# Embedding lookups, pairwise feature dot products and a three-layer perceptron

A Trainium2 kernel in raw Bass, and a series of changes to it. Each change is traced through the code, then its result is given.

The kernel takes the batch in groups of 256 samples, each with 27 feature vectors of 128 values: one dense vector, 10 rows from small tables and 16 rows gathered from HBM by gpsimd. The small tables are held in SBUF as a high and a low part, and the tensor engine looks their rows up by multiplying them with the 0/1 `match` tiles that the vector engine builds from `look_ids`. Gathered rows are transposed through `mid_ps`, and scalar copies all features into `turned`, from which the tensor engine forms each sample's dot products. These go through `grams` and the DRAM tensor `scratch`, whose skewed reads fill `pairs`, and three layers then run through the two banks of `layer_banks`, with scalar emptying them. Each engine runs its own program with the groups overlapped, and counted semaphores such as `look_done`, `mid_out`, `layer1_done` and `hidden2_ready` order the shared buffers.

## The inputs

The reference program's inputs, by name, type and shape:

~~~text
r_dense_features: float32 [2048, 128]
ids: int32 [2048, 26]
tbl_0: float32 [12500, 128]
tbl_1: float32 [12500, 128]
tbl_2: float32 [1250, 128]
tbl_3: float32 [125000, 128]
tbl_4: float32 [12500, 128]
tbl_5: float32 [12500, 128]
tbl_6: float32 [1250, 128]
tbl_7: float32 [12500, 128]
tbl_8: float32 [1000, 128]
tbl_9: float32 [1000, 128]
tbl_10: float32 [1000, 128]
tbl_11: float32 [1000, 128]
tbl_12: float32 [12500, 128]
tbl_13: float32 [1250, 128]
tbl_14: float32 [12500, 128]
tbl_15: float32 [1000, 128]
tbl_16: float32 [1000, 128]
tbl_17: float32 [1000, 128]
tbl_18: float32 [1000, 128]
tbl_19: float32 [1000, 128]
tbl_20: float32 [12500, 128]
tbl_21: float32 [12500, 128]
tbl_22: float32 [1250, 128]
tbl_23: float32 [1000, 128]
tbl_24: float32 [1000, 128]
tbl_25: float32 [1000, 128]
W_top1: float32 [607, 512]
b_top1: float32 [512]
W_top2: float32 [512, 256]
b_top2: float32 [256]
W_top3: float32 [256, 1]
~~~

## The kernel

This version passes the check below.

~~~python
import numpy as np
import concourse.bass as bass
from concourse import mybir
from contextlib import ExitStack
P = 128
D = 128
TABLES = 26
FEATURES = TABLES + 1
LOOKED = [8, 9, 10, 11, 15, 16, 17, 18, 19, 23]
GATHERED = [k for k in range(TABLES) if k not in LOOKED]
ORDER = [0] + [1 + k for k in LOOKED] + [1 + k for k in GATHERED]
LOOKS = len(LOOKED)
LOOK_PAIRS = LOOKS // 2
ID_SLOTS = 5
AHEAD = 6
FIRST_GATHERED = 1 + LOOKS
PARTS = 8
UNIT_OF = 4
UNITS = len(GATHERED) // UNIT_OF
N = 256
TILES = N // P
TURNS = TILES * UNITS
ROW = 32
QUADS = P // ROW
IN_QUAD = N // QUADS
STEPS = 4
IN_STEP = IN_QUAD // STEPS
BLOCK = P // QUADS
RAWS = 3
SPREAD = 112
SHIFTS = (FEATURES - 1) // 2
CHUNK_I = 9
CHUNKS = FEATURES // CHUNK_I
CHUNK_ROWS = CHUNK_I * SHIFTS
WIDTH = FEATURES + SHIFTS
BANK = 512
H1 = 512
H2 = 256
L1 = H1 // P
L2 = H2 // P
def build(nc, dense_t, index_t, look_rows_t, tables, w1_dense, w1_pairs, b1, w2, b2, w3, y):
    fp32, fp32r, int32, int16 = mybir.dt.float32, mybir.dt.float32r, mybir.dt.int32, mybir.dt.int16
    ALU = mybir.AluOpType
    ACT = mybir.ActivationFunctionType
    batch = dense_t.shape[1]
    groups = batch // N
    table_rows = tables[LOOKED[0]].shape[0] // PARTS
    assert batch % N == 0 and all(tables[k].shape[0] == table_rows * PARTS for k in LOOKED)
    assert SPREAD < table_rows <= P and LOOKS % 2 == 0 and len(GATHERED) % UNIT_OF == 0 and FEATURES <= ROW
    assert TURNS == 8 and STEPS == 4 and LOOKS == 10 and AHEAD == 6 and groups > 3
    ctx = ExitStack()
    with ctx:
        def sbuf(name, shape, dt=fp32):
            return ctx.enter_context(nc.sbuf_tensor(name, shape, dt))
        def psum(name, shape):
            return ctx.enter_context(nc.psum_tensor(name, shape, fp32))
        def sem(name):
            return ctx.enter_context(nc.semaphore(name))
        table_high = sbuf("table_high", [P, LOOKS, PARTS, D], fp32r)
        table_low = sbuf("table_low", [P, LOOKS, PARTS, D], fp32r)
        match = [sbuf(f"match{b}", [P, PARTS, N], fp32r) for b in range(2)]
        look_ids = [sbuf(f"look_ids{b}", [P, 2, N], int16) for b in range(ID_SLOTS)]
        row_number = sbuf("row_number", [P, PARTS], int32)
        turned = [sbuf(f"turned{b}", [D, N * FEATURES + ROW - FEATURES]) for b in range(2)]
        rows = [sbuf(f"rows{b}", [P, len(GATHERED), D]) for b in range(2)]
        index = sbuf("index", [P, groups * TILES, len(GATHERED)], int32)
        grams = sbuf("grams", [P, FEATURES, IN_QUAD])
        pairs = sbuf("pairs", [P, 2, CHUNKS, N])
        hidden1 = sbuf("hidden1", [P, L1, N])
        hidden2 = sbuf("hidden2", [P, L2, N])
        dense = sbuf("dense", [D, batch])
        w1_dense_sum = sbuf("w1_dense_sum", [D, H1])
        w1_pairs_sb = sbuf("w1_pairs_sb", [P, CHUNKS, H1])
        w2_sb = sbuf("w2_sb", [P, L1, H2])
        w3_sb = sbuf("w3_sb", [P, L2])
        b1_sb = sbuf("b1_sb", [P, L1])
        b2_sb = sbuf("b2_sb", [P, L2])
        identity = sbuf("identity", [P, P])
        y_row = sbuf("y_row", [1, 2, N])
        raw = [place.rearrange("p a b -> p (a b)")[0:table_rows, 0:PARTS * D]
               for place in (grams[:], pairs[:].rearrange("p h c n -> p (h c) n"), hidden1[:])]
        w1_dense_second = hidden2[:].rearrange("p a b -> p (a b)")
        by_sample = [turned[b][:, 0:N * FEATURES].rearrange("d (n f) -> d n f", f=FEATURES) for b in range(2)]
        scratch = nc.dram_tensor("scratch", (QUADS, ROW, WIDTH, IN_QUAD), fp32).ap()
        look_ps = [psum(f"look_ps{b}", [P, 2, N]) for b in range(2)]
        mid_ps = [psum(f"mid_ps{b}", [P, BANK]) for b in range(3)]
        layer_banks = psum("layer_banks", [P, 2, 2, N])
        layer_ps = [layer_banks[:, b] for b in range(2)]
        raw_ps = layer_banks[:].rearrange("p b h n -> p (b h n)")[0:table_rows]
        row_number_ps = psum("row_number_ps", [P, PARTS])
        first_index_in = sem("first_index_in")
        index_in = sem("index_in")
        look_ids_in = [sem(f"look_ids_in{b}") for b in range(ID_SLOTS)]
        raw_in = [sem(f"raw_in{b}") for b in range(RAWS)]
        dense_in = [sem(f"dense_in{g}") for g in range(groups)]
        w1_dense_in = sem("w1_dense_in")
        weights_in = sem("weights_in")
        gathered = [[sem(f"gathered{b}_{u}") for u in range(UNITS)] for b in range(2)]
        zeroed = sem("zeroed")
        identity_made = sem("identity_made")
        row_numbers_made = sem("row_numbers_made")
        row_numbers_copied = sem("row_numbers_copied")
        pads_zeroed = sem("pads_zeroed")
        tables_high = sem("tables_high")
        raw_copied = sem("raw_copied")
        tables_split = sem("tables_split")
        weights_summed = sem("weights_summed")
        match_ready = sem("match_ready")
        look_done = sem("look_done")
        looked = sem("looked")
        dense_put = sem("dense_put")
        turn_done = sem("turn_done")
        gram_done = sem("gram_done")
        mid_out = sem("mid_out")
        scratch_in = sem("scratch_in")
        pairs_in = sem("pairs_in")
        last_chunk_in = sem("last_chunk_in")
        layer1_done = sem("layer1_done")
        hidden1_ready = sem("hidden1_ready")
        layer2_done = sem("layer2_done")
        hidden2_ready = sem("hidden2_ready")
        layer3_done = sem("layer3_done")
        y_copied = sem("y_copied")
        y_stored = [sem(f"y_stored{b}") for b in range(2)]
        SCRATCH_DMAS = 2 * 16
        PAIRS_DMAS = CHUNKS * QUADS * 16
        WEIGHT_DMAS = 5 * 16
        def after(eng, sem, count):
            if count > 0:
                eng.wait_ge(sem, count)
        def look_number(g, r):
            if g == 0:
                return 2 * r if r < AHEAD else AHEAD + r
            if g == 1 and r < AHEAD:
                return 2 * r + 1
            return LOOKS * g + r
        def pair_number(g, q):
            if g == 0:
                return 2 * q if q < AHEAD // 2 else AHEAD // 2 + q
            if g == 1 and q < AHEAD // 2:
                return 2 * q + 1
            return LOOK_PAIRS * g + q
        def pair_end(number):
            if number < AHEAD:
                return look_number(number % 2, number // 2 * 2 + 1) + 1
            return 2 * number + 2
        PERIOD = TURNS + STEPS
        def turn_number(g, k):
            if g == 0:
                return k
            first = TURNS + PERIOD * (g - 1)
            if k >= STEPS and g + 1 == groups:
                return first + (10, 11, 12, 13)[k - STEPS]
            return first + (2 * k + 1 if k < STEPS else k + STEPS)
        def gram_number(g, k):
            first = TURNS + PERIOD * g
            if g + 1 == groups:
                return first - PERIOD + (8, 9, 14, 15)[k]
            return first + 2 * k
        block = ctx.enter_context(nc.Block())
        def load_pairs(eng, g, c, signal):
            for s in range(QUADS):
                first = s * ROW * WIDTH + c * CHUNK_I * (WIDTH + 1) + 1
                skewed = bass.AP(scratch.tensor, first * IN_QUAD,
                                 [[(WIDTH + 1) * IN_QUAD, CHUNK_I], [IN_QUAD, SHIFTS], [1, IN_QUAD]])
                eng.dma_start(pairs[0:CHUNK_ROWS, g % 2, c, s * IN_QUAD:(s + 1) * IN_QUAD], skewed).then_inc(signal, 16)
        @block.sync
        def _(sp):
            def load_look_ids(g, q):
                number = pair_number(g, q)
                b = number % ID_SLOTS
                if number >= ID_SLOTS:
                    sp.wait_ge(match_ready, pair_end(number - ID_SLOTS))
                sp.dma_start(look_ids[b][:].rearrange("p r n -> p (r n)"),
                             look_rows_t[number:number + 1, :].broadcast_to([P, 2 * N])).then_inc(look_ids_in[b], 16)
            def load_raw(r):
                b = r % RAWS
                rows_of = tables[LOOKED[r]].rearrange("(p c) d -> p (c d)", c=PARTS)
                after(sp, tables_split, r - RAWS + 1)
                sp.dma_start(raw[b][0:SPREAD], rows_of[0:SPREAD]).then_inc(raw_in[b], 16)
                sp.dma_start(raw[b][SPREAD:table_rows], rows_of[SPREAD:table_rows]).then_inc(raw_in[b], 16)
            def load_dense(g):
                sp.dma_start(dense[:, g * N:(g + 1) * N], dense_t[:, g * N:(g + 1) * N]).then_inc(dense_in[g], 16)
            def repack(g):
                sp.wait_ge(mid_out, gram_number(g, STEPS - 1) + 1)
                after(sp, pairs_in, PAIRS_DMAS * g)
                flat = scratch.rearrange("s i j x -> (s i) j x")
                sp.dma_start(flat[:, 0:FEATURES], grams[:]).then_inc(scratch_in, 16)
                sp.dma_start(flat[:, FEATURES:WIDTH], grams[:, 0:SHIFTS]).then_inc(scratch_in, 16)
                sp.wait_ge(scratch_in, SCRATCH_DMAS * (g + 1))
                after(sp, layer1_done, 2 * (g - 1))
                for c in range(CHUNKS if g + 1 < groups else CHUNKS - 1):
                    load_pairs(sp, g, c, pairs_in)
            def store_y(g):
                sp.wait_ge(y_copied, g + 1)
                sp.dma_start(y[:, g * N:(g + 1) * N], y_row[:, g % 2, :]).then_inc(y_stored[g % 2], 16)
            load_raw(0)
            load_look_ids(0, 0)
            load_look_ids(1, 0)
            load_raw(1)
            load_raw(2)
            load_look_ids(0, 1)
            load_look_ids(1, 1)
            load_look_ids(0, 2)
            load_raw(3)
            load_raw(4)
            load_look_ids(1, 2)
            load_look_ids(0, 3)
            load_raw(5)
            load_raw(6)
            load_look_ids(0, 4)
            load_raw(7)
            load_look_ids(1, 3)
            load_raw(8)
            load_look_ids(1, 4)
            load_raw(9)
            load_dense(0)
            sp.wait_ge(gram_done, 1)
            load_dense(1)
            load_look_ids(2, 0)
            sp.wait_ge(look_done, look_number(1, 6) + 1)
            sp.dma_start(w1_dense_sum[:], w1_dense[:, 0, :]).then_inc(w1_dense_in, 16)
            load_look_ids(2, 1)
            sp.wait_ge(look_done, look_number(1, 7) + 1)
            sp.dma_start(w1_dense_second, w1_dense[:, 1, :]).then_inc(w1_dense_in, 16)
            load_look_ids(2, 2)
            sp.wait_ge(look_done, look_number(1, 8) + 1)
            sp.dma_start(w1_pairs_sb[0:CHUNK_ROWS], w1_pairs).then_inc(weights_in, 16)
            sp.dma_start(b1_sb[:], b1).then_inc(weights_in, 16)
            sp.wait_ge(look_done, look_number(1, 9) + 1)
            sp.dma_start(w2_sb[:], w2).then_inc(weights_in, 16)
            sp.dma_start(b2_sb[:], b2).then_inc(weights_in, 16)
            sp.dma_start(w3_sb[:], w3).then_inc(weights_in, 16)
            for g in range(1, groups):
                if g + 1 < groups:
                    load_dense(g + 1)
                    load_look_ids(g + 1, 3)
                repack(g - 1)
                if g + 1 < groups:
                    load_look_ids(g + 1, 4)
                if g >= 2 and g + 1 < groups:
                    store_y(g - 2)
                if g + 2 < groups:
                    for q in range(AHEAD // 2):
                        load_look_ids(g + 2, q)
            repack(groups - 1)
            store_y(groups - 3)
            store_y(groups - 2)
            store_y(groups - 1)
            for b in range(2):
                sp.wait_ge(y_stored[b], 16 * (groups // 2))
        @block.gpsimd
        def _(pool):
            nc.gpsimd.iota(row_number[:], pattern=[[1, PARTS]], base=0,
                           channel_multiplier=PARTS).then_inc(row_numbers_made, 1)
            nc.gpsimd.memset(identity[:], 0.0).then_inc(zeroed, 1)
            pool.wait_ge(zeroed, 1)
            nc.gpsimd.affine_select(out=identity[:], in_=identity[:], compare_op=ALU.not_equal, fill=1.0,
                                    base=0, pattern=[[-1, P]], channel_multiplier=1).then_inc(identity_made, 1)
            pool.wait_ge(first_index_in, 16)
            for j in range(groups * TILES):
                if j == 1:
                    pool.wait_ge(index_in, 16)
                for u in range(UNITS):
                    after(pool, turn_done, UNITS * (j - 2) + u + 1)
                    for n in range(UNIT_OF):
                        at = u * UNIT_OF + n
                        pool.indirect_dma_start(
                            out=rows[j % 2][:, at, :], out_offset=None, in_=tables[GATHERED[at]],
                            in_offset=bass.IndirectOffsetOnAxis(ap=index[:, j, at:at + 1], axis=0),
                        ).then_inc(gathered[j % 2][u], 16)
            pool.wait_ge(scratch_in, SCRATCH_DMAS * groups)
            pool.wait_ge(layer1_done, 2 * (groups - 2))
            load_pairs(pool, groups - 1, CHUNKS - 1, last_chunk_in)
        @block.tensor
        def _(pe):
            def look(g, r):
                number, pair = look_number(g, r), pair_number(g, r // 2)
                if g == 0:
                    pe.wait_ge(tables_split, r + 1)
                after(pe, looked, pair - 1)
                pe.wait_ge(match_ready, number + 1)
                for c in range(PARTS):
                    for part in (table_high, table_low):
                        last = nc.tensor.matmul(look_ps[pair % 2][:, r % 2, :], part[0:table_rows, r, c, :],
                                                match[number % 2][0:table_rows, c, :],
                                                start=(c == 0 and part is table_high),
                                                stop=(c == PARTS - 1 and part is table_low))
                last.then_inc(look_done, 1)
            def turn(g, k):
                j, u = g * TILES + k // UNITS, k % UNITS
                number = turn_number(g, k)
                after(pe, mid_out, number - 2)
                pe.wait_ge(gathered[j % 2][u], 16 * UNIT_OF * (j // 2 + 1))
                for n in range(UNIT_OF):
                    last = nc.tensor.transpose(mid_ps[number % 3][:, n * P:(n + 1) * P],
                                               rows[j % 2][:, u * UNIT_OF + n, :], identity[:])
                last.then_inc(turn_done, 1)
            def gram(g, k):
                number = gram_number(g, k)
                if k == 0:
                    pe.wait_ge(mid_out, turn_number(g, TURNS - 1 if g + 1 < groups else UNITS - 1) + 1)
                    pe.wait_ge(looked, pair_number(g, LOOK_PAIRS - 1) + 1)
                    pe.wait_ge(dense_put, g + 1)
                if k == STEPS // TILES and g + 1 == groups:
                    pe.wait_ge(mid_out, turn_number(g, TURNS - 1) + 1)
                after(pe, mid_out, number - 2)
                for i in range(IN_STEP):
                    for s in range(QUADS):
                        x = k * IN_STEP + i
                        n = (x // BLOCK * P + s * BLOCK + x % BLOCK) * FEATURES
                        last = nc.tensor.matmul(
                            mid_ps[number % 3][s * ROW:(s + 1) * ROW, i * FEATURES:(i + 1) * FEATURES],
                            turned[g % 2][:, n:n + ROW], turned[g % 2][:, n:n + FEATURES], start=True, stop=True)
                last.then_inc(gram_done, 1)
            def layer1(g, o):
                if o == 0 and g + 1 < groups:
                    pe.wait_ge(pairs_in, PAIRS_DMAS * (g + 1))
                if o == 0 and g + 1 == groups:
                    pe.wait_ge(pairs_in, PAIRS_DMAS * (g + 1) - QUADS * 16)
                    pe.wait_ge(last_chunk_in, QUADS * 16)
                if o == 2:
                    after(pe, y_copied, g)
                if o == 0:
                    pe.wait_ge(dense_in[g], 16)
                nc.tensor.matmul(layer_ps[o // 2][:, o % 2, :], w1_dense_sum[:, o * P:(o + 1) * P],
                                 dense[:, g * N:(g + 1) * N], start=True, stop=False)
                for c in range(CHUNKS):
                    last = nc.tensor.matmul(layer_ps[o // 2][:, o % 2, :], w1_pairs_sb[0:CHUNK_ROWS, c, o * P:(o + 1) * P],
                                            pairs[0:CHUNK_ROWS, g % 2, c, :], start=False, stop=(c == CHUNKS - 1))
                if o % 2 == 1:
                    last.then_inc(layer1_done, 1)
            def layer2(g):
                pe.wait_ge(hidden1_ready, L1 * (g + 1))
                for o in range(L2):
                    for c in range(L1):
                        last = nc.tensor.matmul(layer_ps[0][:, o, :], w2_sb[:, c, o * P:(o + 1) * P], hidden1[:, c, :],
                                                start=(c == 0), stop=(c == L1 - 1))
                last.then_inc(layer2_done, 1)
            def layer3(g):
                pe.wait_ge(hidden2_ready, L2 * (g + 1))
                for c in range(L2):
                    last = nc.tensor.matmul(layer_ps[1][0:1, 0, :], w3_sb[:, c:c + 1], hidden2[:, c, :],
                                            start=(c == 0), stop=(c == L2 - 1))
                last.then_inc(layer3_done, 1)
            pe.wait_ge(identity_made, 1)
            pe.wait_ge(pads_zeroed, 2)
            for r in range(AHEAD):
                look(0, r)
                look(1, r)
                if r > 0:
                    turn(0, r - 1)
            look(0, 6)
            turn(0, 5)
            look(0, 7)
            turn(0, 6)
            look(0, 8)
            turn(0, 7)
            look(0, 9)
            for g in range(1, groups - 1):
                if g == 2:
                    pe.wait_ge(weights_summed, 1)
                    pe.wait_ge(weights_in, WEIGHT_DMAS)
                gram(g - 1, 0)
                turn(g, 0)
                look(g, 6)
                if g >= 2:
                    layer1(g - 2, 0)
                    layer1(g - 2, 1)
                gram(g - 1, 1)
                turn(g, 1)
                look(g, 7)
                if g >= 2:
                    layer1(g - 2, 2)
                    layer1(g - 2, 3)
                gram(g - 1, 2)
                turn(g, 2)
                look(g, 8)
                if g >= 2:
                    layer2(g - 2)
                gram(g - 1, 3)
                turn(g, 3)
                look(g, 9)
                if g >= 2:
                    layer3(g - 2)
                turn(g, 4)
                look(g + 1, 0)
                look(g + 1, 1)
                turn(g, 5)
                look(g + 1, 2)
                turn(g, 6)
                look(g + 1, 3)
                turn(g, 7)
                look(g + 1, 4)
                look(g + 1, 5)
            g = groups - 1
            for k in range(STEPS):
                gram(g - 1, k)
                turn(g, k)
                look(g, AHEAD + k)
            layer1(g - 2, 0)
            layer1(g - 2, 1)
            gram(g, 0)
            layer1(g - 2, 2)
            gram(g, 1)
            turn(g, 4)
            turn(g, 5)
            turn(g, 6)
            turn(g, 7)
            layer1(g - 2, 3)
            gram(g, 2)
            layer2(g - 2)
            gram(g, 3)
            layer3(g - 2)
            for g in (groups - 2, groups - 1):
                for o in range(L1):
                    layer1(g, o)
                layer2(g)
                layer3(g)
        @block.vector
        def _(dve):
            def matches(g, r):
                number, pair = look_number(g, r), pair_number(g, r // 2)
                b = pair % ID_SLOTS
                if r % 2 == 0:
                    dve.wait_ge(look_ids_in[b], 16 * (pair // ID_SLOTS + 1))
                after(dve, look_done, number - 1)
                shape = [table_rows, PARTS, N]
                nc.vector.tensor_tensor(
                    match[number % 2][0:table_rows],
                    look_ids[b][0:table_rows, r % 2].unsqueeze(1).broadcast_to(shape),
                    row_number_ps[0:table_rows].unsqueeze(2).broadcast_to(shape),
                    ALU.is_equal).then_inc(match_ready, 1)
            def split_low(r):
                dve.wait_ge(tables_high, r + 1)
                dve.wait_ge(raw_copied, r + 1)
                nc.vector.tensor_tensor(table_low[0:table_rows, r].rearrange("p c d -> p (c d)"), raw_ps,
                                        table_high[0:table_rows, r].bitcast(fp32).rearrange("p c d -> p (c d)"),
                                        ALU.subtract).then_inc(tables_split, 1)
            dve.wait_ge(row_numbers_made, 1)
            nc.vector.tensor_copy(row_number_ps[:], row_number[:]).then_inc(row_numbers_copied, 1)
            for b in range(2):
                nc.vector.memset(turned[b][:, N * FEATURES:], 0.0).then_inc(pads_zeroed, 1)
            dve.wait_ge(row_numbers_copied, 1)
            for r in range(LOOKS):
                matches(0, r)
                split_low(r)
                if r < AHEAD:
                    matches(1, r)
            for r in range(AHEAD, LOOKS):
                matches(1, r)
            dve.wait_ge(w1_dense_in, 2 * 16)
            nc.vector.tensor_tensor(w1_dense_sum[:], w1_dense_sum[:], w1_dense_second, ALU.add).then_inc(weights_summed, 1)
            for g in range(2, groups):
                for r in range(LOOKS):
                    matches(g, r)
        @block.scalar
        def _(act):
            def split_high(r):
                act.wait_ge(raw_in[r % RAWS], 2 * 16 * (r // RAWS + 1))
                nc.scalar.copy(table_high[0:table_rows, r].rearrange("p c d -> p (c d)"),
                               raw[r % RAWS]).then_inc(tables_high, 1)
            def copy_raw(r):
                after(act, tables_split, r)
                nc.scalar.copy(raw_ps, raw[r % RAWS]).then_inc(raw_copied, 1)
            def take_look(g, pair):
                number = pair_number(g, pair)
                act.wait_ge(look_done, pair_end(number))
                nc.scalar.copy(by_sample[g % 2][:, :, 1 + 2 * pair:3 + 2 * pair],
                               look_ps[number % 2][:].rearrange("d f n -> d n f")).then_inc(looked, 1)
            def take_turned(g, k):
                tile, u = k // UNITS, k % UNITS
                act.wait_ge(turn_done, TURNS * g + k + 1)
                first = FIRST_GATHERED + u * UNIT_OF
                nc.scalar.copy(by_sample[g % 2][:, tile * P:(tile + 1) * P, first:first + UNIT_OF],
                               mid_ps[turn_number(g, k) % 3][:].rearrange("d (f x) -> d x f", f=UNIT_OF)).then_inc(mid_out, 1)
            def put_dense(g):
                act.wait_ge(dense_in[g], 16)
                nc.scalar.copy(by_sample[g % 2][:, :, 0].rearrange("d (t s x) -> d s t x", t=TILES, s=QUADS),
                               dense[:, g * N:(g + 1) * N].rearrange("d (s t x) -> d s t x", t=TILES, s=QUADS)).then_inc(
                                   dense_put, 1)
            def take_gram(g, k):
                act.wait_ge(gram_done, STEPS * g + k + 1)
                if k == 0:
                    after(act, scratch_in, SCRATCH_DMAS * g)
                nc.scalar.copy(grams[:, :, k * IN_STEP:(k + 1) * IN_STEP],
                               mid_ps[gram_number(g, k) % 3][:, 0:IN_STEP * FEATURES].rearrange(
                                   "p (x j) -> p j x", j=FEATURES)).then_inc(mid_out, 1)
            def relu1(g, half):
                act.wait_ge(layer1_done, 2 * g + half + 1)
                for o in (2 * half, 2 * half + 1):
                    nc.scalar.activation(hidden1[:, o, :], layer_ps[half][:, o % 2, :], ACT.Relu,
                                         bias=b1_sb[:, o:o + 1]).then_inc(hidden1_ready, 1)
            def relu2(g):
                act.wait_ge(layer2_done, g + 1)
                for o in range(L2):
                    nc.scalar.activation(hidden2[:, o, :], layer_ps[0][:, o, :], ACT.Relu,
                                         bias=b2_sb[:, o:o + 1]).then_inc(hidden2_ready, 1)
            def copy_y(g):
                act.wait_ge(layer3_done, g + 1)
                after(act, y_stored[g % 2], 16 * (g // 2))
                nc.scalar.copy(y_row[:, g % 2, :], layer_ps[1][0:1, 0, :]).then_inc(y_copied, 1)
            nc.scalar.dma_start(index[:, 0], index_t[:, 0:len(GATHERED)]).then_inc(first_index_in, 16)
            nc.scalar.dma_start(index[:, 1:].rearrange("p a b -> p (a b)"),
                                index_t[:, len(GATHERED):]).then_inc(index_in, 16)
            for r in range(RAWS):
                split_high(r)
                if r == 0:
                    copy_raw(0)
            for r in range(AHEAD):
                copy_raw(r + 1)
                if r % 2 == 1:
                    take_look(0, r // 2)
                    take_look(1, r // 2)
                split_high(r + RAWS)
                if r > 0:
                    take_turned(0, r - 1)
            copy_raw(7)
            split_high(9)
            take_turned(0, 5)
            copy_raw(8)
            take_look(0, 3)
            take_turned(0, 6)
            copy_raw(9)
            take_turned(0, 7)
            take_look(0, 4)
            put_dense(0)
            act.wait_ge(tables_split, LOOKS)
            for g in range(1, groups - 1):
                if g == 2:
                    act.wait_ge(weights_summed, 1)
                    act.wait_ge(weights_in, WEIGHT_DMAS)
                take_gram(g - 1, 0)
                take_turned(g, 0)
                if g >= 2:
                    relu1(g - 2, 0)
                take_gram(g - 1, 1)
                take_turned(g, 1)
                take_look(g, 3)
                if g >= 2:
                    relu1(g - 2, 1)
                take_gram(g - 1, 2)
                take_turned(g, 2)
                if g >= 2:
                    relu2(g - 2)
                take_gram(g - 1, 3)
                take_turned(g, 3)
                take_look(g, 4)
                if g >= 2:
                    copy_y(g - 2)
                take_turned(g, 4)
                take_look(g + 1, 0)
                take_turned(g, 5)
                put_dense(g)
                take_turned(g, 6)
                take_look(g + 1, 1)
                take_turned(g, 7)
                take_look(g + 1, 2)
            g = groups - 1
            take_gram(g - 1, 0)
            take_turned(g, 0)
            take_gram(g - 1, 1)
            take_turned(g, 1)
            take_look(g, 3)
            take_gram(g - 1, 2)
            take_turned(g, 2)
            put_dense(g)
            take_gram(g - 1, 3)
            take_turned(g, 3)
            take_look(g, 4)
            relu1(g - 2, 0)
            take_gram(g, 0)
            take_gram(g, 1)
            take_turned(g, 4)
            take_turned(g, 5)
            take_turned(g, 6)
            take_turned(g, 7)
            relu1(g - 2, 1)
            take_gram(g, 2)
            relu2(g - 2)
            take_gram(g, 3)
            copy_y(g - 2)
            for g in (groups - 2, groups - 1):
                for half in range(2):
                    relu1(g, half)
                relu2(g)
                copy_y(g)
def kernel(**inputs):
    import concourse.bacc as bacc
    from concourse.bass_utils import run_bass_kernel_spmd
    a = {name: np.ascontiguousarray(value) for name, value in inputs.items()}
    w1, w2, w3 = a["W_top1"], a["W_top2"], a["W_top3"]
    batch = a["ids"].shape[0]
    groups = batch // N
    n_pairs = FEATURES * (FEATURES - 1) // 2
    w1_dense = np.stack([w1[:D], w1[D + n_pairs:]], axis=1)
    row_of = {}
    for i in range(FEATURES):
        for j in range(i + 1, FEATURES):
            row_of[i, j] = D + len(row_of)
    order = []
    for i in range(FEATURES):
        for s in range(1, SHIFTS + 1):
            one, two = ORDER[i], ORDER[(i + s) % FEATURES]
            order.append(row_of[min(one, two), max(one, two)])
    w1_pairs = w1[order].reshape(CHUNKS, CHUNK_ROWS, H1).transpose(1, 0, 2)
    index = a["ids"][:, GATHERED].reshape(batch // P, P, len(GATHERED)).transpose(1, 0, 2).reshape(P, -1)
    low_halves = np.ascontiguousarray(a["ids"]).view(np.int16).reshape(batch, TABLES, -1)[:, :, 0]
    look_rows = low_halves[:, LOOKED].reshape(groups, N, LOOK_PAIRS, 2).transpose(0, 2, 3, 1)
    opening = look_rows[0:2, 0:AHEAD // 2].transpose(1, 0, 2, 3).reshape(-1, 2 * N)
    look_rows = np.concatenate([opening, look_rows[0, AHEAD // 2:].reshape(-1, 2 * N),
                                look_rows[1, AHEAD // 2:].reshape(-1, 2 * N), look_rows[2:].reshape(-1, 2 * N)])
    dense_t = a["r_dense_features"].reshape(groups, TILES, QUADS, BLOCK, D).transpose(4, 0, 2, 1, 3).reshape(D, batch)
    arrays = {
        "dense_t": dense_t, "index": index, "look_rows": look_rows,
        **{f"table{k}": a[f"tbl_{k}"] for k in range(TABLES)},
        "w1_dense": w1_dense, "w1_pairs": w1_pairs, "b1": a["b_top1"].reshape(L1, P).T,
        "w2": w2.reshape(L1, P, H2).transpose(1, 0, 2), "b2": a["b_top2"].reshape(L2, P).T,
        "w3": w3.reshape(L2, P).T,
    }
    arrays = {name: np.ascontiguousarray(v) for name, v in arrays.items()}
    nc = bacc.Bacc("TRN2", target_bir_lowering=False, num_devices=1, dynamic_dma_scratch_size=4096)
    ap = {name: nc.dram_tensor(f"in_{name}", v.shape, mybir.dt.from_np(v.dtype), kind="ExternalInput").ap()
          for name, v in arrays.items()}
    y = nc.dram_tensor("out_y", (1, batch), mybir.dt.float32, kind="ExternalOutput").ap()
    build(nc, ap["dense_t"], ap["index"], ap["look_rows"], [ap[f"table{k}"] for k in range(TABLES)],
          ap["w1_dense"], ap["w1_pairs"], ap["b1"], ap["w2"], ap["b2"], ap["w3"], y)
    result = run_bass_kernel_spmd(nc, [{f"in_{name}": v for name, v in arrays.items()}], core_ids=[0])
    out = result.results[0]["out_y"].reshape(groups, QUADS, TILES, BLOCK)
    return np.ascontiguousarray(out.transpose(0, 2, 1, 3)).reshape(batch, 1)
~~~

## The check

Each version is built for the chip and then run in the instruction-level simulator with its race detector on. The run must end, and the outputs must be finite and agree with the reference within bounds. A version can fail by a data race (a PSUM bank conflict among them), a semaphore race, a deadlock, NaN or inf, wrong values, a read of memory that it has not written, or a refusal by the build. The simulator fills memory that was never written with NaN and refuses most reads of bytes that still belong to an earlier tile.

## Change 1, to the kernel above

~~~diff
--- before.py
+++ after.py
@@ -194,6 +194,7 @@
             def store_y(g):
                 sp.wait_ge(y_copied, g + 1)
                 sp.dma_start(y[:, g * N:(g + 1) * N], y_row[:, g % 2, :]).then_inc(y_stored[g % 2], 16)
+            sp.dma_start(index[:, 0], index_t[:, 0:len(GATHERED)]).then_inc(first_index_in, 16)
             load_raw(0)
             load_look_ids(0, 0)
             load_look_ids(1, 0)
@@ -500,7 +501,6 @@
                 act.wait_ge(layer3_done, g + 1)
                 after(act, y_stored[g % 2], 16 * (g // 2))
                 nc.scalar.copy(y_row[:, g % 2, :], layer_ps[1][0:1, 0, :]).then_inc(y_copied, 1)
-            nc.scalar.dma_start(index[:, 0], index_t[:, 0:len(GATHERED)]).then_inc(first_index_in, 16)
             nc.scalar.dma_start(index[:, 1:].rearrange("p a b -> p (a b)"),
                                 index_t[:, len(GATHERED):]).then_inc(index_in, 16)
             for r in range(RAWS):
@@ -515,21 +515,18 @@
                 split_high(r + RAWS)
                 if r > 0:
                     take_turned(0, r - 1)
-            copy_raw(7)
             split_high(9)
             take_turned(0, 5)
-            copy_raw(8)
             take_look(0, 3)
             take_turned(0, 6)
-            copy_raw(9)
             take_turned(0, 7)
             take_look(0, 4)
+            act.wait_ge(dense_in, 16)
             put_dense(0)
             act.wait_ge(tables_split, LOOKS)
+            act.wait_ge(weights_summed, 1)
+            act.wait_ge(weights_in, WEIGHT_DMAS)
             for g in range(1, groups - 1):
-                if g == 2:
-                    act.wait_ge(weights_summed, 1)
-                    act.wait_ge(weights_in, WEIGHT_DMAS)
                 take_gram(g - 1, 0)
                 take_turned(g, 0)
                 if g >= 2:
@@ -605,8 +602,7 @@
             order.append(row_of[min(one, two), max(one, two)])
     w1_pairs = w1[order].reshape(CHUNKS, CHUNK_ROWS, H1).transpose(1, 0, 2)
     index = a["ids"][:, GATHERED].reshape(batch // P, P, len(GATHERED)).transpose(1, 0, 2).reshape(P, -1)
-    low_halves = np.ascontiguousarray(a["ids"]).view(np.int16).reshape(batch, TABLES, -1)[:, :, 0]
-    look_rows = low_halves[:, LOOKED].reshape(groups, N, LOOK_PAIRS, 2).transpose(0, 2, 3, 1)
+    look_rows = a["ids"][:, LOOKED].reshape(groups, N, LOOK_PAIRS, 2).transpose(0, 2, 3, 1)
     opening = look_rows[0:2, 0:AHEAD // 2].transpose(1, 0, 2, 3).reshape(-1, 2 * N)
     look_rows = np.concatenate([opening, look_rows[0, AHEAD // 2:].reshape(-1, 2 * N),
                                 look_rows[1, AHEAD // 2:].reshape(-1, 2 * N), look_rows[2:].reshape(-1, 2 * N)])
~~~

The change moves the first index load to sync, removes the last three `copy_raw` calls, adds a `dense_in` wait, hoists the scalar weight waits above the loop, and keeps `look_rows` at the width of `ids`. Two things are to be checked: whether every `raw_copied` count that `split_low` waits for is reached, and whether `dense_in` in `act.wait_ge(dense_in, 16)` is a single semaphore.

Scalar keeps `copy_raw(0)` and `copy_raw(r + 1)` for r = 0 to 5, so `raw_copied` ends at 7, while `split_low(7)` waits for 8. `dense_in` is a list with one semaphore per group, so `act.wait_ge(dense_in, 16)` names no single semaphore. Both are faults: the first can show only in a run, and the second stands in the body under `@block.scalar`.

The body under `@block.sync` comes earlier in `build` and, right after `load_raw(0)`, calls `load_look_ids(0, 0)`. On the host `look_rows` now keeps the type of `a["ids"]`. That type is int32, since a scalar DMA fills the int32 `index` from the same ids. `mybir.dt.from_np(v.dtype)` passes int32 on to the DRAM tensor, while `look_ids` is declared `int16`.

The Trainium skill's "DMA: Bandwidth & Descriptors" states that a cast during a DMA is possible only when GpSimd issues it. `sp.dma_start` would have to cast int32 to int16, so the build stops there, before scalar's body.

Verdict: the build refuses it.

Result: the version was refused by the build.

~~~text
ValueError: only gpsimd can initiate dmas that cast (dtypes that differ, or float32r to float32r), but attempted to cast in_=AP(tensor=DRamTensorHandle(name='in_look_rows', shape=VecI64([40, 512]), dtype=dt.int32, base_partition=0, manual_sbuf_range=None, manual_base_name=None, donated_from=None), offset=0, ap=[[0, 128], [1, 512]], const_val=None, runtime_checks=(), dep_tracking_offset=None) to out=AP(tensor=SBTensorHandle(name='look_ids0', shape=VecI64([128, 2, 256]), dtype=dt.int16, base_partition=0, manual_sbuf_range=None, manual_base_name=None, donated_from=None), offset=0, ap=[[512, 128], [1, 512]], const_val=None, runtime_checks=(), dep_tracking_offset=None)
  line 622, in kernel: build(nc, ap["dense_t"], ap["index"], ap["look_rows"], [ap[f"table{k}"] for k in range(TABLES)],
  line 167, in build: @block.sync
[cut]
~~~

## Change 2, to the kernel above

~~~diff
--- before.py
+++ after.py
@@ -194,6 +194,7 @@
             def store_y(g):
                 sp.wait_ge(y_copied, g + 1)
                 sp.dma_start(y[:, g * N:(g + 1) * N], y_row[:, g % 2, :]).then_inc(y_stored[g % 2], 16)
+            sp.dma_start(index[:, 0], index_t[:, 0:len(GATHERED)]).then_inc(first_index_in, 16)
             load_raw(0)
             load_look_ids(0, 0)
             load_look_ids(1, 0)
@@ -500,7 +501,6 @@
                 act.wait_ge(layer3_done, g + 1)
                 after(act, y_stored[g % 2], 16 * (g // 2))
                 nc.scalar.copy(y_row[:, g % 2, :], layer_ps[1][0:1, 0, :]).then_inc(y_copied, 1)
-            nc.scalar.dma_start(index[:, 0], index_t[:, 0:len(GATHERED)]).then_inc(first_index_in, 16)
             nc.scalar.dma_start(index[:, 1:].rearrange("p a b -> p (a b)"),
                                 index_t[:, len(GATHERED):]).then_inc(index_in, 16)
             for r in range(RAWS):
@@ -516,12 +516,12 @@
                 if r > 0:
                     take_turned(0, r - 1)
             copy_raw(7)
-            split_high(9)
             take_turned(0, 5)
             copy_raw(8)
+            split_high(9)
             take_look(0, 3)
+            copy_raw(9)
             take_turned(0, 6)
-            copy_raw(9)
             take_turned(0, 7)
             take_look(0, 4)
             put_dense(0)
~~~

The change issues the load of `index[:, 0]` from sync instead of scalar, and on scalar moves `split_high(9)` after `copy_raw(8)` and `copy_raw(9)` before `take_turned(0, 6)`. Two things are to be checked: whether `first_index_in` still covers `index[:, 0]` before the first gathers, and whether the waits of `split_high(9)` and `copy_raw(9)` can be met by work that does not depend on later scalar instructions.

Sync now begins with the DMA into `index[:, 0]`, which raises `first_index_in` by 16. Gpsimd waits for `first_index_in` at 16 before the gathers of j = 0, which read only that column, and for `index_in` at `j == 1`. Scalar's DMA fills `index[:, 1:]`, so the two writes are disjoint and need no mutual order. The first gathers are covered.

`split_high(9)` waits for `raw_in[0]` at 128, the sum over tables 0, 3, 6 and 9. `load_raw(9)` needs `tables_split` at 7, which `copy_raw(7)` has already awaited; the id loads ahead of it ask for at most 11 of `match_ready`, and `take_look(1, 2)` has already seen 12 looks.

`copy_raw(9)` needs `tables_split` at 9, from `split_low(8)`. That takes `tables_high` 9 from `split_high(8)`, `raw_copied` 9 from `copy_raw(8)`, and `matches(0, 8)`, which waits for 13 looks, ending with `look(0, 6)`. All the scalar work involved stands earlier. `copy_raw(9)` still follows `split_high(9)`, whose `raw_in[0]` wait covers its read of `raw[0]`.

Verdict: it passes the check.

Result: the version passed the check.

## Change 3, on top of change 2

~~~diff
--- before.py
+++ after.py
@@ -476,7 +476,6 @@
                 nc.scalar.copy(by_sample[g % 2][:, tile * P:(tile + 1) * P, first:first + UNIT_OF],
                                mid_ps[turn_number(g, k) % 3][:].rearrange("d (f x) -> d x f", f=UNIT_OF)).then_inc(mid_out, 1)
             def put_dense(g):
-                act.wait_ge(dense_in[g], 16)
                 nc.scalar.copy(by_sample[g % 2][:, :, 0].rearrange("d (t s x) -> d s t x", t=TILES, s=QUADS),
                                dense[:, g * N:(g + 1) * N].rearrange("d (s t x) -> d s t x", t=TILES, s=QUADS)).then_inc(
                                    dense_put, 1)
@@ -501,14 +500,10 @@
                 act.wait_ge(layer3_done, g + 1)
                 after(act, y_stored[g % 2], 16 * (g // 2))
                 nc.scalar.copy(y_row[:, g % 2, :], layer_ps[1][0:1, 0, :]).then_inc(y_copied, 1)
-            nc.scalar.dma_start(index[:, 1:].rearrange("p a b -> p (a b)"),
-                                index_t[:, len(GATHERED):]).then_inc(index_in, 16)
+            nc.scalar.dma_start(index[:].rearrange("p a b -> p (a b)"), index_t).then_inc(index_in, 16)
             for r in range(RAWS):
                 split_high(r)
-                if r == 0:
-                    copy_raw(0)
             for r in range(AHEAD):
-                copy_raw(r + 1)
                 if r % 2 == 1:
                     take_look(0, r // 2)
                     take_look(1, r // 2)
~~~

The change drops the `dense_in[g]` wait from `put_dense`, loads all of `index` in scalar's one DMA, and removes the `copy_raw` calls for tables 0 to 6. Two things are to be checked: whether the accesses to `index[:, 0]` by the sync load, the scalar load and the first gathers are ordered, and whether `raw_copied` reaches each count that `split_low` waits for.

Sync's first instruction copies `index_t[:, 0:len(GATHERED)]` into `index[:, 0]`, 16 words per partition, and raises `first_index_in`. Scalar's first instruction now copies the whole `index_t` into the whole `index`, those 16 words included, with no wait before it. The DMAs sit on two queues, and only a waited semaphore would order them, so two writes of `index[:, 0]` are unordered. The gathers of j = 0 read that column after `first_index_in` alone. Both copies bring the same words, so either order leaves the same words in that column; the race detector still faults it.

`copy_raw` remains only for tables 7, 8 and 9, while `split_low(0)` waits for `raw_copied` at 1. `copy_raw(7)` stands behind `split_high(3)`, which waits for `raw_in[0]` at 64; `load_raw(3)` waits for `tables_split` at 1, which `split_low(0)` must give. That circle is a second fault, and `put_dense`, now reading `dense` unwaited, lies behind it. The index writes open both programs, so the race is met first.

Verdict: it fails with a data race.

Result: the version failed with a data race.

~~~text
RaceCondition: Single-core race (core 0)
WRITE(index) without proper synchronization with prior op WRITE(index) that updates first_index_in to 16, but this WRITE only waited on first_index_in >= 0. Both are SDMA packets (numbered per (queue, engine) ring, over the whole run, in the order their producers registered them): prior is packets on HWDGE queue of SP (qSPDynamicHW) engines 0,1,2,3,4,5,6,7,8,9,10,11,12,13,14,15 (#0 on engine 0); current is packets on HWDGE queue of Activation (qActDynamicHW) engines 0,1,2,3,4,5,6,7,8,9,10,11,12,13,14,15 (#0 on engine 0): different DMA queues, and nothing but a waited semaphore orders packets a [cut]
[cut]
~~~
